# A change to a kernel

A Trainium2 kernel in raw Bass. Each change is traced through the code before it is run; then its result is given, and at the end why.

## The inputs

From the reference program:

~~~python
kernel_name = 'mk_gnn_resnorm_d1_gnn_r8_da2d11'
~~~

The reference program's inputs, by name, type and shape:

~~~text
x: float32 [6250, 128]
src: int32 [100000]
dst: int32 [100000]
L0_gnn_W_msg_1: float32 [128, 128]
L0_gnn_b_msg_1: float32 [128]
L0_gnn_W_msg_2: float32 [128, 128]
L0_gnn_b_msg_2: float32 [128]
L0_gnn_W_msg_3: float32 [128, 128]
L0_gnn_b_msg_3: float32 [128]
L0_gnn_W_att_1: float32 [256, 1]
L0_gnn_b_att_1: float32 [1]
L0_gnn_W_att_2: float32 [256, 1]
L0_gnn_b_att_2: float32 [1]
L0_gnn_W_att_3: float32 [256, 1]
L0_gnn_b_att_3: float32 [1]
L0_gnn_W_c1: float32 [256, 128]
L0_gnn_b_c1: float32 [128]
L0_gnn_W_c2: float32 [128, 128]
L0_gnn_b_c2: float32 [128]
~~~

## The kernel

This version passes the check below. Parts that the changes do not touch are left out, as marked.

~~~python
import itertools
import math
import numpy as np
import concourse.bass as bass
import concourse.mybir as mybir
from contextlib import ExitStack
P = 128
HEADS = 3
WIN = 48
TILES = 2
GROUP = TILES * P
ROW = P + HEADS
CHUNK = 4
COLS = CHUNK * P
# ... lines 15 to 17 left out
PARTS = 3 * HEADS
SUMS = (HEADS + 1) * WIN
CELL = 32
SUMS_AT = 64
FLT_MAX = 3.4028234663852886e38
EPS = 1e-5
HOT = 3
HOT_GROUPS = 94
HOT_WIDTHS = (6, 9, 10)
PAIRS = 2
# ... lines 28 to 34 stand in the diff
    f32, bf16, i32 = mybir.dt.float32, mybir.dt.bfloat16, mybir.dt.int32
    ALU, ACT, AX = mybir.AluOpType, mybir.ActivationFunctionType, mybir.AxisListType.X
    n_nodes = x.shape[0]
    n_blocks = -(-n_nodes // P)
    n_cols = n_blocks * P
    n_pad = -(-max(n_cols, n_nodes + WIN) // 32) * 32
    n_chunks = -(-n_blocks // CHUNK)
    n_groups = -(-n_edges // GROUP)
    n_rows = -(-n_groups // P)
# ... lines 44 to 46 left out
    n_hot = HOT_GROUPS
    hot_nodes = HOT * P
# ... lines 49 to 53 left out
    def width_of(g):
        if g < n_hot:
            return HOT_WIDTHS[g // CELL]
        share = min(1.0, (g // CELL + 1) * CELL / n_groups)
        mean = 2 * GROUP * n_nodes / n_edges * share
        return min(WIN, 4 * -(-int(mean + 12 * share + 2 + 3.99) // 4))
# ... lines 60 to 66 left out
    with ctx:
        def sb(name, shape, dt=f32):
            return ctx.enter_context(nc.sbuf_tensor(name, shape, dt))
        def sem(name):
            return ctx.enter_context(nc.semaphore(name))
        counts_flat = sb("counts", [P, hot_nodes * n_blocks], u16)
        counts = counts_flat[:, :].rearrange("p (b d) -> p b d", b=n_blocks)
        logits_or_x = sb("logits_or_x", [P, max(HEADS * hot_nodes, TWO * COLS)])
# ... lines 75 to 87 stand in the diff
        w_logit = rest_w[:, 4 * P:4 * P + 2 * HEADS]
        bc1 = rest_w[:, 4 * P + 2 * HEADS:4 * P + 2 * HEADS + 1]
        row_b = sb("row_b", [P, 2 * P + HEADS])
        b3_all, bc2_all, b_logit = row_b[:, 0:P], row_b[:, P:2 * P], row_b[:, 2 * P:2 * P + HEADS]
        ident = sb("ident", [P, P])
        columns = sb("columns", [P, WIN])
# ... lines 94 to 100 stand in the diff
        eps_col = sb("eps_col", [P, 1])
        less_col = sb("less_col", [P, 1])
        less_col_i = sb("less_col_i", [P, 1], i32)
        n_hot_w = HEADS * hot_nodes
        FIN = max(6 * COLS, THREE * n_hot_w)
        fin = sb("fin", [P, FIN])
        x_fin = fin[:, 0:2 * COLS].rearrange("p (j i f) -> p j i f", j=2, f=P)
        y_fin = fin[:, 2 * COLS:4 * COLS].rearrange("p (j i f) -> p j i f", j=2, f=P)
        v_fin = fin[:, 4 * COLS:5 * COLS].rearrange("p (i f) -> p i f", f=P)
        hidden = fin[:, 5 * COLS:6 * COLS]
        node_sums = sb("node_sums", [P, 2, CHUNK, HEADS + 1])
        scale = sb("scale", [P, 2, CHUNK, HEADS])
# ... lines 113 to 117 left out
        HOT_RING = 2 * PAIRS * TILES
        n_lo, n_comb = HOT_RING * P // 2, HOT_RING * hot_cols // 2
        hot_lo = fin[:, 0:n_lo].bitcast(bf16).rearrange("p (j c) -> p j c", c=P)
        hot_comb = fin[:, n_lo:n_lo + n_comb].bitcast(bf16).rearrange("p (j c) -> p j c", c=hot_cols)
        at_index = n_lo + n_comb
        lo_t = fin[:, at_index:at_index + n_hot * TILES].rearrange("p (g h) -> p g h", h=TILES)
        at_index += n_hot * TILES
        comb_t = fin[:, at_index:at_index + n_hot * TILES].rearrange("p (g h) -> p g h", h=TILES)
        at_index += n_hot * TILES
        assert at_index >= n_ids
# ... lines 128 to 134 stand in the diff
        hot_wt = fin[:, 0:THREE * n_hot_w].rearrange("p (j k d) -> p j k d", j=THREE, k=HEADS)
        n_out = HOT * HEADS * (P + 1)
        assert n_out <= FIN - 2 * 2 * COLS
        hot_out = fin[:, FIN - n_out:FIN].rearrange("p (h k f) -> p h k f", h=HOT, k=HEADS)
        ids_i = fin[:, 0:n_ids].bitcast(i32).rearrange("p (r e) -> p r e", e=GROUP)
        dst_left = sb("dst_left", [P, n_rows, GROUP])
        src_t = sb("src_t", [P, TILES, n_groups], i32)
        dst_t = sb("dst_t", [P, n_groups, TILES])
        win_col = sb("win_col", [P, n_rows])
        wide = sb("wide", [P, n_rows])
        least = sb("least", [P, 1])
# ... lines 146 to 152 stand in the diff
            for d in dims:
                n *= d
            view = work[:, at:at + n]
            if len(dims) == 2:
                view = view.rearrange("p (a b) -> p a b", a=dims[0])
            if len(dims) == 3:
                view = view.rearrange("p (a b c) -> p a b c", a=dims[0], b=dims[1])
            if len(dims) == 4:
                view = view.rearrange("p (a b c d) -> p a b c d", a=dims[0], b=dims[1], c=dims[2])
            return view, at + n
        bank = [ctx.enter_context(nc.psum_tensor(f"bank{i}", [P, 512], f32)) for i in range(8)]
        h1, at = area(0, 2, COLS)
        h2, at = area(at, 2, COLS)
        rows, at = area(at, 2, CHUNK, ROW)
        T_RING = 5
        x_ring, at = area(at, T_RING, COLS)
# ... lines 169 to 174 stand in the diff
        acc_flat = acc[:, :, :].rearrange("p k n -> p (k n)")
        n_zeros = HEADS * n_pad
        by_pool = 9 * n_zeros // 19
        by_act = -(-(n_zeros - by_pool) // n_chunks)
        by_dve = -(-n_pad // n_chunks)
# ... lines 180 to 182 left out
        s_x = [sem(f"s_x{c}") for c in range(n_chunks)]
# ... lines 184 to 195 left out
        s_tab = [sem(f"s_tab{j}") for j in range(2)]
        s_split = sem("s_split")
        s_qt = [sem(f"s_qt{j}") for j in range(2)]
# ... lines 199 to 204 stand in the diff
                part = parts[:, blocks, j * HEADS:(j + 1) * HEADS]
                chain(dve.tensor_copy(part, value))
                if j < 2:
                    chain(dve.tensor_tensor(part_rest[:, blocks, :], value, part, ALU.subtract))
                    value = part_rest[:, blocks, :]
        def chained(eng, s):
            count = [0]
            def chain(instruction):
                count[0] += 1
                instruction.then_inc(s, 1)
                eng.wait_ge(s, count[0])
            return chain
        def column(v):
            return v.rearrange("(p o) -> p o", o=1)
        with nc.Block() as block:
            @block.sync
            def _(sp):
                def load_x(c):
# ... lines 223 to 225 left out
                    sp.dma_start(x_ring[:, c % T_RING, 0:n], x_t[:, c * COLS:c * COLS + n]).then_inc(s_x[c], 16)
                def store_rows(c):
                    n = nodes_of(c)
                    sp.wait_ge(s_row, c + 1)
                    if n == COLS:
                        to = table[c * COLS:(c + 1) * COLS, :].rearrange("(i p) f -> p i f", p=P)
                        of = rows[:, c % 2, :, :]
                    else:
                        to, of = table[c * COLS:n_nodes, :], rows[0:n, c % 2, 0, :]
                    sp.dma_start(to, of).then_inc(s_tab[c % 2], 16)
                def store_parts(c):
                    nb = blocks_of(c) + (c == n_chunks - 1)
                    at = c * CHUNK
                    sp.wait_ge(s_split, SPLIT_STEPS * (c + 1))
                    sp.dma_start(q_table[at * P:(at + nb) * P, :].rearrange("(i p) q -> p i q", p=P),
                                 parts[:, at:at + nb, :]).then_inc(s_qt[c % 2], 16)
# ... lines 242 to 244 left out
                sp.dma_start(row_b[:, :], b_rows.partition_broadcast(P)).then_inc(s_wu, 16)
# ... lines 246 to 248 left out
                sp.dma_start(src_t[:, :, :], src).then_inc(s_src, 16)
                load_x(4)
                for c in range(n_chunks):
# ... lines 252 to 261 stand in the diff
                act.dma_start(first_w[:, :], w_first).then_inc(s_wa, 16)
                act.wait_ge(s_const, 3)
                for s in range(n_chunks + 3):
                    if s < n_chunks:
# ... lines 266 to 274 left out
                        act.activation(h1[:, c % 2, 0:n], bank[L1_BANKS[c % 2]][:, 0:n], ACT.Relu,
                                       bias=b1[:, 0:1]).then_inc(s_h1, 1)
                    if 0 <= s - 3 < n_chunks:
# ... lines 278 to 280 left out
                        act.activation(rows[0:m, d % 2, 0:nb, 0:P], rows[0:m, d % 2, 0:nb, 0:P],
                                       ACT.Relu).then_inc(s_row, 1)
            @block.vector
            def _(dve):
# ... lines 285 to 292 left out
                for g in range(0, n_rows * P, CELL):
                    of = slice(g % P, g % P + CELL), slice(g // P, g // P + 1)
# ... lines 295 to 298 left out
                for g in range(0, n_hot, CELL):
                    of = slice(g, min(g + CELL, n_hot)), slice(0, 1)
# ... lines 301 to 304 left out
                for s in range(n_chunks + 2):
                    if s < n_chunks:
# ... lines 307 to 312 left out
                        dve.tensor_scalar(h2[:, c % 2, 0:n], bank[L2_BANKS[c % 2]][:, 0:n], b2[:, 0:1], 0.0,
                                          ALU.add, ALU.max).then_inc(s_h2, 1)
# ... lines 315 to 321 stand in the diff
                        dve.wait_ge(s_dst, 1)
                    if 0 <= s - 1 < n_chunks:
# ... lines 324 to 331 left out
                        dve.tensor_tensor(per_node[0:m, mine, 0:HEADS], logits[:, :, HEADS:2 * HEADS],
                                          b_logit[0:m, :].unsqueeze(1).to_broadcast([m, nb, HEADS]),
                                          ALU.add).then_inc(s_pq, 1)
                        dve.tensor_tensor(rows[0:m, d % 2, 0:nb, 0:P],
# ... lines 336 to 338 left out
                                          ALU.add).then_inc(s_msg, 1)
# ... lines 340 to 396 left out
        gath, at = area(0, RING, CHUNK, ROW)
        dist, at2 = area(at, n_rows, GROUP)
        assert at2 <= WORK and n_rows * GROUP // 2 <= CHUNK * ROW
        dist_near = work[:, (RING - 1) * CHUNK * ROW:(RING - 1) * CHUNK * ROW + n_rows * GROUP // 2]
        dist_near = dist_near.bitcast(bf16).rearrange("p (r e) -> p r e", e=GROUP)
        wt, at = area(at, THREE, CHUNK * HEADS * WIN)
        mask, at = area(at, THREE, CHUNK * WIN)
# ... lines 404 to 439 stand in the diff
        finals = [(sum(sizes[:c]), nb) for c, nb in enumerate(sizes)]
        FINAL_EVERY, FINAL_STEPS = (4, 3), 7
        def expected_end(c):
            share = math.sqrt(min(1.0, sum(finals[c]) * P / n_nodes))
            most = share * n_edges + 6 * math.sqrt(share * (1 - share) * n_edges)
# ... lines 445 to 463 left out
        s_left = sem("s_left")
# ... lines 465 to 468 left out
        s_near = [sem(f"s_near{j}") for j in range(NEAR)]
        s_qw = [sem(f"s_qw{j}") for j in range(Q_RING)]
        s_gap = sem("s_gap")
        s_hot = sem("s_hot")
# ... lines 473 to 477 left out
        s_a = sem("s_a")
        s_mask = sem("s_mask")
# ... lines 480 to 485 stand in the diff
        s_hl = sem("s_hl")
        s_hb = [sem(f"s_hb{j}") for j in range(BLOCKS)]
        s_hr = sem("s_hr")
        s_he = sem("s_he")
# ... lines 490 to 495 stand in the diff
        s_sum = sem("s_sum")
        s_acc = sem("s_acc")
        s_xf = [sem(f"s_xf{j}") for j in range(2)]
        s_xg = [sem(f"s_xg{j}") for j in range(2)]
# ... lines 500 to 505 stand in the diff
        s_f2 = sem("s_f2")
        s_fx = sem("s_fx")
# ... lines 508 to 513 left out
        FIRST_BANK, SECOND_BANK, THIRD_BANK = SIDE_BANKS
        def halves(c):
# ... lines 516 to 523 stand in the diff
            b, nb = finals[c]
            whole = min(nb, n_nodes // P - b)
# ... lines 526 to 535 left out
        def final_pe(pe, c, step, summed):
            b, nb = finals[c]
            if step == 0:
                if c == 0:
                    pe.wait_ge(s_wu, 32)
                if summed is not None:
                    if c == 0:
                        pe.wait_ge(s_ha, 2 * HOT)
                    pe.wait_ge(s_acc, summed)
                if c >= 1:
                    pe.wait_ge(s_fv, all_scaled(c - 1))
                for i in range(nb):
                    last = pe.transpose(bank[FIRST_BANK][:, i * 4:(i + 1) * 4],
                                        sums_all[:, (b + i) * P:(b + i + 1) * P],
                                        ident[SUMS_AT:SUMS_AT + 4, SUMS_AT:SUMS_AT + 4])
                last.then_inc(s_ft, 1)
            elif step in (1, 2) and step <= len(halves(c)):
                half = step - 1
                if half >= 1:
                    pe.wait_ge(s_fv, scaled_to(c, half - 1))
                else:
                    pe.wait_ge(s_fs, 3 * c + 1)
                for i in halves(c)[half]:
                    to = bank[(FIRST_BANK, SECOND_BANK)[i % 2]]
                    nodes = slice((b + i) * P, (b + i + 1) * P)
# ... lines 561 to 563 left out
                last.then_inc(s_fu, 1)
            elif step == 3:
# ... lines 566 to 570 left out
                pe.wait_ge(s_fv, all_scaled(c))
# ... lines 572 to 574 left out
                last.then_inc(s_fr, 1)
            elif step == 4:
                pe.wait_ge(s_fh, c + 1)
                for i in range(nb):
                    last = pe.matmul(bank[THIRD_BANK][:, i * P:(i + 1) * P], hidden[:, i * P:(i + 1) * P],
# ... lines 580 to 587 stand in the diff
                if c >= 1:
                    act.wait_ge(s_f2, c)
# ... lines 590 to 596 stand in the diff
        FINAL_Y = 3
        def final_dve(dve, c, step):
            nb, two = finals[c][1], c % 2
            if step == 1:
# ... lines 601 to 603 left out
                if c >= 1:
                    dve.wait_ge(s_fv, all_scaled(c - 1))
                sums = node_sums[:, two, 0:nb, :]
                dve.tensor_scalar_max(sums, bank[FIRST_BANK][:, 0:nb * 4].rearrange(
                    "p (i j) -> p i j", j=4), 1.0).then_inc(s_fs, 1)
                dve.wait_ge(s_xf[two], 16 * pieces_to(c))
                dve.tensor_tensor(x_fin[:, two, 0:nb, :], x_fin[:, two, 0:nb, :],
                                  bc2_all[:, :].unsqueeze(1).to_broadcast([P, nb, P]), ALU.add).then_inc(s_fx, 1)
                dve.wait_ge(s_fs, 3 * c + 1)
                dve.reciprocal(sums, sums).then_inc(s_fs, 1)
                dve.wait_ge(s_fs, 3 * c + 2)
                dve.scalar_tensor_tensor(scale[:, two, 0:nb, :], sums[:, :, 0:HEADS], 1.0 / HEADS,
                                         sums[:, :, HEADS:HEADS + 1].to_broadcast([P, nb, HEADS]),
                                         ALU.mult, ALU.mult).then_inc(s_fs, 1)
# ... lines 618 to 640 stand in the diff
                if c >= 2:
                    dve.wait_ge(s_fo[two], 16 * pieces_to(c - 2))
                dve.tensor_tensor(y_fin[:, two, 0:nb, :], bank[THIRD_BANK][:, 0:nb * P].rearrange(
                    "p (i f) -> p i f", f=P), x_fin[:, two, 0:nb, :], ALU.add).then_inc(s_fy, 1)
# ... lines 645 to 652 left out
            elif step == 6:
                dve.wait_ge(s_fd, c + 1)
                dve.reciprocal(spread[:, two, 0:nb], spread[:, two, 0:nb]).then_inc(s_fi, 1)
# ... lines 656 to 660 left out
        def final_sp(sp):
            def load(c):
                if c >= 2:
                    sp.wait_ge(s_fy, FINAL_Y * (c - 2) + 1)
                    sp.wait_ge(s_fr, c - 1)
# ... lines 666 to 678 left out
        def edge_pass(first):
# ... lines 680 to 698 left out
            def final_steps(i):
                return [(c, i - at) for c, at in enumerate(final_at) if first and 0 <= i - at < FINAL_STEPS]
            n_steps = max(n_units, final_at[-1] + FINAL_STEPS) if first else n_units
            def by_dve(i):
# ... lines 703 to 726 left out
            with nc.Block() as block:
# ... lines 728 to 743 left out
                def _(sp):
# ... lines 745 to 752 left out
                    def load_q(i):
                        if i >= Q_RING:
                            sp.wait_ge(s_q, i - Q_RING + 1)
                        for j, g in enumerate(order[i]):
                            sp.dma_start(q_win[0:WIN, i % Q_RING, j * PARTS:(j + 1) * PARTS],
                                         q_table[bass.ds(window(g), WIN), :]).then_inc(s_qw[i % Q_RING], 16)
# ... lines 759 to 770 left out
                    if first:
                        for k in range(HEADS):
                            for h in range(HOT):
                                at = (k * HOT + h) * P
                                sp.dma_start(column(hot_table[at:at + P]), per_node[:, h, k:k + 1]).then_inc(s_hl, 16)
                    sp.wait_ge(s_nt, 16)
                    for i in range(NEAR):
# ... lines 778 to 790 stand in the diff
                            load_near(i)
# ... lines 792 to 797 stand in the diff
                            sp.wait_ge(s_hm, n_blocks)
                            for c in range(2):
                                load(c)
                        for c, step in final_steps(at):
# ... lines 802 to 805 left out
                    for j in range(NEAR):
                        sp.wait_ge(s_near[j], 16 * len(range(j, n_units, NEAR)))
# ... lines 808 to 812 left out
                def _(pe):
# ... lines 814 to 836 left out
                    def add_edges(i):
                        sums, rows_here, w = bank[SUM_BANKS[i % THREE]], rows_of(i), width(i)
                        pe.wait_ge(s_wt, i + 1)
                        if i >= THREE:
                            pe.wait_ge(s_acc, groups_to(i - THREE))
                        for j in range(len(order[i])):
# ... lines 843 to 847 left out
                            for h in range(TILES):
                                t = j * TILES + h
                                last = pe.matmul(sums[SUMS_AT:SUMS_AT + HEADS + 1, at + HEADS * w:at + HEADS * w + w],
                                                 a_col[:, i % THREE, t, :], mask_of(i)[:, t, :],
# ... lines 852 to 857 stand in the diff
                                pe.wait_ge(s_cadd, g - THREE + 1)
                            if g == LEFT_NEXT:
                                pe.wait_ge(s_left, len(LEFT_STEPS) + 1)
                            for h in range(TILES):
                                t = g * TILES + h
                                pe.wait_ge(s_oh, t + 1)
                                pe.matmul(bank[SIDE_BANKS[g % THREE]][:, 0:n], hot_lo[:, t % HOT_RING, :],
                                          hot_comb[:, t % HOT_RING, 0:n], start=h == 0,
                                          stop=h == TILES - 1).then_inc(s_ct, 1)
                    def hot_edges(b):
                        m = block_nodes(b)
                        rows_here = hot_block[0:m, b % BLOCKS, 0:1 + P]
                        if b == 0:
                            pe.wait_ge(s_cadd, n_hot)
# ... lines 872 to 876 left out
                        for h in range(HOT):
                            for k in range(HEADS):
                                last = pe.matmul(bank[SIDE_BANKS[h]][:, k * (P + 1):(k + 1) * (P + 1)],
                                                 hot_wt[0:m, b % THREE, k, h * P:(h + 1) * P], rows_here,
# ... lines 881 to 887 stand in the diff
                            for k in range(HEADS):
                                pe.transpose(to[:, k * P:(k + 1) * P], hot_out[:, h, k, 1:1 + P], ident[:, :])
                            sums = to[SUMS_AT:SUMS_AT + HEADS + 1, HEADS * P:(HEADS + 1) * P]
                            for d in range(most):
# ... lines 892 to 899 left out
                    for i in range(n_steps):
# ... lines 901 to 906 left out
                        if i == LEFT_PE:
                            pe.wait_ge(s_left, len(LEFT_STEPS))
                            if first:
                                pe.wait_ge(s_cadd, LEFT_FREE)
                            pe.transpose(bank[LEFT_BANK][0:1, 0:P], least[:, :], ident[:, :]).then_inc(s_least, 1)
# ... lines 912 to 918 left out
                def _(act):
                    def hot_logits(b):
                        m = block_nodes(b)
                        here = hot_wt[0:m, b % THREE, :, :]
# ... lines 923 to 926 left out
                        if b >= THREE:
                            act.wait_ge(s_hm, b - THREE + 1)
                        for k in range(HEADS):
                            act.activation(here[:, k, :], hot_ld[0:m, k, :], ACT.Relu,
                                           bias=hot_block[0:m, b % BLOCKS, 1 + P + k:2 + P + k]).then_inc(s_hr, 1)
# ... lines 932 to 938 left out
                    def one_hot(i):
# ... lines 940 to 943 left out
                        if before:
                            act.wait_ge(s_hot, before)
                        act.wait_ge(s_near[i % NEAR], 16 * (i // NEAR + 1))
                        act.activation(gap[0:WIN, 0:n * GROUP], near[:, i % NEAR, 0:n * GROUP], ACT.Abs,
                                       bias=less_col[0:WIN, 0:1]).then_inc(s_gap, 1)
                        act.wait_ge(s_gap, before + 1)
# ... lines 950 to 970 stand in the diff
                            hot_logits(i - HOT_AT)
                        if first and 0 <= i - HOT_AT - 1 < n_blocks:
# ... lines 973 to 980 stand in the diff
                    chain(dve.tensor_reduce(win_col[:, :], dst_left[:, :, :], AX, ALU.min))
                    if first:
                        chain(dve.tensor_tensor(win_col[:, :], win_col[:, :], cap[:, :], ALU.min))
# ... lines 984 to 1005 left out
                    if first:
# ... lines 1007 to 1015 left out
                        for g in range(0, n_hot, CELL):
                            cell, w = slice(g, min(g + CELL, n_hot)), float(width_of(g))
# ... lines 1018 to 1022 left out
                    def one_hots(step):
                        if step >= 2:
                            dve.wait_ge(s_ct, (step - 1) * PAIRS * TILES)
                        groups = range(step * PAIRS, min((step + 1) * PAIRS, n_hot))
                        for g in groups:
# ... lines 1028 to 1035 stand in the diff
                        for g in range(step * PAIRS, min((step + 1) * PAIRS, n_hot)):
                            w = width_of(g)
                            start = hot_window(g)
                            dve.wait_ge(s_ct, (g + 1) * TILES)
                            if g >= 1:
                                dve.wait_ge(s_cadd, g)
                            here = counts[:, :, bass.ds(start, w)]
# ... lines 1043 to 1061 stand in the diff
                        dve.scalar_tensor_tensor(hot_wt[0:m, b % THREE, k, :], bank[EXP_BANK][0:m, 0:hot_nodes],
                                                 FLT_MAX, counts[0:m, b, :], ALU.min, ALU.mult).then_inc(s_hw, 1)
                    def copy_hot():
                        dve.wait_ge(s_hm, n_blocks)
# ... lines 1066 to 1068 left out
                    def add_hot(done):
                        dve.wait_ge(s_acc, done)
                        for h in range(HOT):
# ... lines 1072 to 1078 stand in the diff
                                              of[SUMS_AT:SUMS_AT + HEADS + 1, HEADS * P:(HEADS + 1) * P],
                                              ALU.add).then_inc(s_ha, 1)
                        dve.wait_ge(s_ha, 2 * HOT)
                    def one_hot(i):
                        n = len(order[i])
                        if i >= THREE:
                            dve.wait_ge(s_q, i - THREE + 1)
                        dve.wait_ge(s_near[i % NEAR], 16 * (i // NEAR + 1))
                        dve.tensor_scalar(hot[0:WIN, i % THREE, 0:n * GROUP], near[:, i % NEAR, 0:n * GROUP],
                                          less_col[0:WIN, 0:1], 0.0, ALU.add, ALU.is_equal).then_inc(s_eq, 1)
# ... lines 1089 to 1095 stand in the diff
                                                     ALU.subtract)
                        elif step == 1:
                            last = dve.tensor_tensor(hit[:, :, :], hit[:, :, :],
                                                     wide[:, :].unsqueeze(2).to_broadcast([P, n_rows, GROUP]),
# ... lines 1100 to 1106 left out
                        last.then_inc(s_left, 1)
                    def another_pass():
                        dve.wait_ge(s_least, 1)
                        dve.tensor_reduce(least_all[:, :], bank[LEFT_BANK][0:1, 0:P], AX,
                                          ALU.min).then_inc(s_left, 1)
                        dve.wait_ge(s_left, len(LEFT_STEPS) + 1)
                        if first:
                            dve.scalar_tensor_tensor(more[:, :], least_all[:, :], DONE, late[:, :],
                                                     ALU.is_lt, ALU.max).then_inc(s_left, 1)
                        else:
                            dve.tensor_scalar(more[:, :], least_all[:, :], DONE, None, ALU.is_lt).then_inc(s_left, 1)
# ... lines 1118 to 1128 left out
                    def logits_of(i):
# ... lines 1130 to 1136 left out
                        dve.tensor_tensor(mine, mine, rows_of(i)[:, 0:n, P:ROW], ALU.add).then_inc(s_lg, 1)
                    def weights(i):
                        n, w = n_tiles(i), width(i)
                        dve.wait_ge(s_exp, i + 1)
                        if i >= THREE:
                            dve.wait_ge(s_sum, groups_to(i - THREE))
# ... lines 1143 to 1147 left out
                        dve.tensor_tensor(wt_of(i).rearrange("p t (k w) -> p t k w", w=w),
                                          mask_of(i).unsqueeze(2).to_broadcast([P, n, HEADS, w]),
                                          a_col[:, i % THREE, 0:n, 0:HEADS].unsqueeze(3).to_broadcast(
                                              [P, n, HEADS, w]), ALU.mult).then_inc(s_wt, 1)
                    def add_sums(i):
                        w = width(i)
                        dve.wait_ge(s_sum, groups_to(i))
                        for j, g in enumerate(order[i]):
                            start = window(g)
                            done = groups_to(i) - len(order[i]) + j
                            if done >= 1:
# ... lines 1159 to 1170 stand in the diff
                    logits_of(0)
                    weights(0)
                    for i in range(n_steps):
# ... lines 1174 to 1213 left out
        edge_pass(first=True)
# ... lines 1215 to 1251 left out
def laid_out(v):
    n_edges = v["src"].shape[0]
    n_groups = -(-n_edges // GROUP)
    n_rows = -(-n_groups // P)
# ... lines 1256 to 1259 left out
    columns = lambda names: [v[f"L0_gnn_{name}"].reshape(P, -1) for name in names]
    halves = lambda name: list(v[f"L0_gnn_{name}"].reshape(2, P, -1))
# ... lines 1262 to 1273 left out
def kernel(**inputs):
# ... lines 1275 to 1282 left out
    table = nc.dram_tensor("message_table", (n, ROW), mybir.dt.float32, kind="Internal").ap()
    hot_table = nc.dram_tensor("hot_logits", (HEADS * HOT * P,), mybir.dt.float32, kind="Internal").ap()
# ... lines 1285 to 1292 left out
~~~

## The check

Each version is built for the chip and then run in the instruction-level simulator with its race detector on. The run must end, and the outputs must be finite and agree with the reference within bounds. A version can fail by a data race, a semaphore race, a deadlock, NaN or inf, wrong values, a read of memory that it has not written, or a refusal by the build. The simulator fills memory that was never written with NaN and refuses most reads of bytes that still belong to an earlier tile.

## Change 1, to the kernel above

~~~diff
--- before.py
+++ after.py
@@ -28,7 +28,7 @@
 RING = 9
 TWO, THREE = 2, 3
 AHEAD = 3
-NEAR = 8
+NEAR = 7
 Q_RING = 6
 REGS = 16
 def gnn_program(nc, x, x_t, src, dst, w_first, w_rest, b_rows, table, hot_table, near_table, q_table, out, n_edges):
@@ -75,13 +75,12 @@
         hot_ld = logits_or_x[:, 0:HEADS * hot_nodes].rearrange("p (k d) -> p k d", k=HEADS)
         x_cols = logits_or_x[:, 0:TWO * COLS].rearrange("p (j n) -> p j n", j=TWO)
         cap = sb("cap", [P, n_rows])
-        acc = sb("acc", [P, HEADS, n_pad])
-        shared = sb("shared", [P, n_pad])
-        win_row = shared[32:33, 0:n_rows * P].bitcast(i32)
-        sums_all = shared[SUMS_AT:SUMS_AT + HEADS + 1, :]
-        free = n_rows * P
-        assert free + NEAR * COLS // 2 <= n_pad and n_rows * P <= free
-        near = shared[0:WIN, free:free + NEAR * COLS // 2].bitcast(bf16).rearrange("p (j e) -> p j e", e=COLS)
+        acc = sb("acc", [P, HEADS + 1, n_pad])
+        sums_all = acc[SUMS_AT:SUMS_AT + HEADS + 1, HEADS, :]
+        side = sb("side", [P, NEAR * COLS // 2])
+        near = side[0:WIN, :].bitcast(bf16).rearrange("p (j e) -> p j e", e=COLS)
+        win_row = side[SUMS_AT:SUMS_AT + 1, 0:n_rows * P].bitcast(i32)
+        assert WIN <= SUMS_AT and n_rows * P <= NEAR * COLS // 2
         rest_w = sb("rest_w", [P, 4 * P + 2 * HEADS + 1])
         w3, wc2 = rest_w[:, 0:P], rest_w[:, 3 * P:4 * P]
         wc1 = rest_w[:, P:3 * P].rearrange("p (h f) -> p h f", h=2)
@@ -94,7 +93,6 @@
         hot_cols = max(HOT_WIDTHS) * n_blocks
         columns_i = counts_flat[:, :].bitcast(i32)[:, 0:hot_cols]
         per_node = sb("per_node", [P, n_blocks, HEADS])
-        part_rest = sb("part_rest", [P, n_blocks, HEADS])
         parts = sb("parts", [P, n_blocks + 1, PARTS], bf16)
         zero_col = sb("zero_col", [P, 1])
         one_col = sb("one_col", [P, 1])
@@ -128,7 +126,7 @@
         iota16 = fin[:, at_index:at_index + hot_cols // 2].bitcast(f16)
         assert hot_cols % 2 == 0
         at_index += hot_cols // 2
-        tally = fin[:, at_index:at_index + max(HOT_WIDTHS)]
+        tally_sum = fin[:, at_index:at_index + max(HOT_WIDTHS)]
         at_index += max(HOT_WIDTHS)
         same = fin[:, at_index:at_index + GROUP // 2].bitcast(bf16)
         assert at_index + GROUP // 2 <= FIN
@@ -146,7 +144,7 @@
         least_all = sb("least_all", [1, 1])
         late = sb("late", [1, 1])
         more = sb("more", [1, 1], i32)
-        WORK = 9440
+        WORK = 7868
         work = sb("work", [P, WORK])
         def area(at, *dims):
             n = 1
@@ -169,6 +167,7 @@
         first_w, at = area(at, 2 * P + 2)
         w1, w2 = first_w[:, 0:P], first_w[:, P:2 * P]
         b1, b2 = first_w[:, 2 * P:2 * P + 1], first_w[:, 2 * P + 1:2 * P + 2]
+        part_rest, at = area(at, n_blocks, HEADS)
         assert at <= WORK
         L1_BANKS, L2_BANKS, L3_BANK, LOGIT_BANK = (0, 1), (2, 5), 3, 6
         assert n_hot <= P < n_groups
@@ -199,6 +198,7 @@
         s_dst = sem("s_dst")
         s_counts = sem("s_counts")
         SPLIT_STEPS = 5
+        LAST_PARTS = n_chunks - 3
         def split_parts(dve, chain, blocks):
             value = per_node[:, blocks, 0:HEADS]
             for j in range(3):
@@ -252,10 +252,12 @@
                     if c + T_RING < n_chunks:
                         load_x(c + T_RING)
                     store_rows(c)
+                    if 0 <= c - 1 < LAST_PARTS:
+                        store_parts(c - 1)
+                for c in range(LAST_PARTS, n_chunks):
                     store_parts(c)
                 for j in range(2):
                     sp.wait_ge(s_tab[j], 16 * len(range(j, n_chunks, 2)))
-                    sp.wait_ge(s_qt[j], 16 * len(range(j, n_chunks, 2)))
                 sp.wait_ge(s_src, 16)
             @block.scalar
             def _(act):
@@ -315,7 +317,7 @@
                     if s == 0:
                         dve.wait_ge(s_wu, 32)
                     if s < n_chunks:
-                        dve.memset(sums_all[:, s * by_dve:min((s + 1) * by_dve, n_pad)], 0.0)
+                        dve.memset(acc[:, HEADS, s * by_dve:min((s + 1) * by_dve, n_pad)], 0.0)
                     if s == 3:
                         dve.wait_ge(s_ids, 16)
                         dve.tensor_copy(dst_left[:, :, :], ids_i[:, :, :]).then_inc(s_dst, 1)
@@ -404,36 +406,43 @@
         logit, at = area(at, TWO, CHUNK * HEADS)
         expo, at = area(at, TWO, CHUNK * HEADS)
         a_col, at = area(at, THREE, CHUNK, HEADS + 1)
-        gap, at = area(at, COLS // 2)
-        gap = gap.bitcast(bf16)
-        hot, at = area(at, THREE * COLS // 2)
-        hot = hot.bitcast(bf16).rearrange("p (j e) -> p j e", j=THREE)
-        q_win, at = area(at, Q_RING * TILES * PARTS // 2)
-        q_win = q_win.bitcast(bf16).rearrange("p (j q) -> p j q", j=Q_RING)
+        upper, on = side[SUMS_AT:SUMS_AT + WIN, :], n_rows * P
+        gap = upper[:, on:on + COLS // 2].bitcast(bf16)
+        on += COLS // 2
+        hot = upper[:, on:on + THREE * COLS // 2].bitcast(bf16).rearrange("p (j e) -> p j e", j=THREE)
+        on += THREE * COLS // 2
+        q_win = upper[:, on:on + Q_RING * TILES * PARTS // 2].bitcast(bf16).rearrange("p (j q) -> p j q", j=Q_RING)
+        assert on + Q_RING * TILES * PARTS // 2 <= NEAR * COLS // 2
         most = max(HOT_WIDTHS)
         start_hot, at = area(at, (hot_nodes + most) // 2)
         start_hot = start_hot.bitcast(bf16)
         tally_rows, at = area(at, most * (HEADS + 1) // 2)
         tally_rows = tally_rows.bitcast(bf16).rearrange("p (j k) -> p j k", k=HEADS + 1)
-        hit, at2 = area(at, n_rows, GROUP)
-        assert at2 <= WORK
         at_free = at
+        hit = logits_or_x[:, 0:n_rows * GROUP].rearrange("p (r e) -> p r e", e=GROUP)
+        assert n_rows * GROUP <= HEADS * hot_nodes
         BLOCKS = 4
         hot_block, at = area(at, BLOCKS, 1 + ROW)
         assert at <= WORK
         LOGITS_BANK, SUM_BANKS, EXP_BANK, SIDE_BANKS = 1, (0, 2, 3), 4, (5, 6, 7)
         assert HOT * P <= HEADS * P and (HEADS + 1) * P <= 512
         first_order = [tuple(range(g, min(g + pair, n_groups))) for g in range(n_hot, n_groups, pair)]
-        LEFT_STEPS, LEFT_PE, LEFT_END = (0, 1, 2, 3), 4, 5
+        LEFT_STEPS, LEFT_PE, LEFT_END = (0, 15, 16, 17), 18, 19
         COUNT_STEPS = -(-n_hot // PAIRS)
         HOT_AT = COUNT_STEPS + 2
-        assert LEFT_END < HOT_AT
+        assert LEFT_END < HOT_AT - 4 and LEFT_PE * PAIRS < n_hot
         LEFT_FREE = (LEFT_PE + 1) * PAIRS - THREE + 1
         LEFT_NEXT = (LEFT_PE + 1) * PAIRS
         LEFT_BANK = SIDE_BANKS[LEFT_NEXT % THREE]
         hot_end = HOT_AT + n_blocks + 2
         HOT_ADDED = 3
-        TALLY_STEPS = 2 + sum(width_of(g) for g in range(0, n_hot, CELL))
+        INDEX_STEPS = 5 + len(range(0, n_hot, CELL))
+        edges = [0, CELL, SUMS_AT, n_hot]
+        assert HOT_WIDTHS[0] <= HOT_WIDTHS[1] <= HOT_WIDTHS[2] and SUMS_AT == 2 * CELL
+        tally_parts = [(slice(0, n_hot), d) for d in range(HOT_WIDTHS[0])]
+        tally_parts += [(slice(a, b), d) for j, (a, b) in enumerate(zip(edges, edges[1:]))
+                        for d in range(HOT_WIDTHS[0], HOT_WIDTHS[j])]
+        assert LEFT_STEPS[0] + len(tally_parts) < LEFT_STEPS[1]
         sizes = [CHUNK] * (n_blocks // CHUNK - 1)
         rest = n_blocks - sum(sizes) - 1
         sizes += [rest - rest // 2, rest // 2, 1]
@@ -480,6 +489,8 @@
         s_wt = sem("s_wt")
         s_ix = sem("s_ix")
         s_oh = sem("s_oh")
+        s_lod = sem("s_lod")
+        s_lo = sem("s_lo")
         s_ct = sem("s_ct")
         s_cadd = sem("s_cadd")
         s_ones = sem("s_ones")
@@ -490,6 +501,7 @@
         s_hw = sem("s_hw")
         s_hm = sem("s_hm")
         s_hd = sem("s_hd")
+        s_tally = sem("s_tally")
         s_hc = sem("s_hc")
         s_hp = sem("s_hp")
         s_ha = sem("s_ha")
@@ -500,6 +512,7 @@
         s_ft = sem("s_ft")
         s_fs = sem("s_fs")
         s_fu = sem("s_fu")
+        s_fk = sem("s_fk")
         s_fv = sem("s_fv")
         s_fr = sem("s_fr")
         s_fh = sem("s_fh")
@@ -516,8 +529,9 @@
             return [range(a, min(a + 2, finals[c][1])) for a in range(0, finals[c][1], 2)]
         def halves_to(c, half):
             return sum(len(halves(d)) for d in range(c)) + half + 1
+        ADDED = HEADS - 1
         def scaled_to(c, half):
-            return sum(HEADS * finals[d][1] for d in range(c)) + HEADS * sum(len(b) for b in halves(c)[:half + 1])
+            return sum(ADDED * finals[d][1] for d in range(c)) + ADDED * sum(len(b) for b in halves(c)[:half + 1])
         def all_scaled(c):
             return scaled_to(c, len(halves(c)) - 1)
         def rows_of_final(c, ring, of):
@@ -580,8 +594,18 @@
                                      wc2[:, :], start=True, stop=True)
                 last.then_inc(s_f2, 1)
         def final_act(act, c, step):
-            nb = finals[c][1]
-            if step == 4:
+            nb, two = finals[c][1], c % 2
+            if step in (2, 3) and step - 1 <= len(halves(c)):
+                half = step - 2
+                act.wait_ge(s_fu, halves_to(c, half))
+                if half == 0:
+                    act.wait_ge(s_fs, 3 * (c + 1))
+                    if c >= 1:
+                        act.wait_ge(s_fr, c)
+                for i in halves(c)[half]:
+                    act.activation(v_fin[:, i, :], bank[(FIRST_BANK, SECOND_BANK)[i % 2]][:, 0:P], ACT.Copy,
+                                   scale=scale[:, two, i, 0:1]).then_inc(s_fk, 1)
+            elif step == 4:
                 if c == 0:
                     act.wait_ge(s_wu, 32)
                 act.wait_ge(s_fr, c + 1)
@@ -590,7 +614,6 @@
                 act.activation(hidden[:, 0:nb * P], bank[THIRD_BANK][:, 0:nb * P], ACT.Relu,
                                bias=bc1[:, 0:1]).then_inc(s_fh, 1)
             elif step == 5:
-                two = c % 2
                 act.wait_ge(s_fy, FINAL_Y * (c + 1))
                 act.activation(spread[:, two, 0:nb], moments[:, two, 0:nb, 1], ACT.Sqrt,
                                bias=eps_col[:, 0:1]).then_inc(s_fd, 1)
@@ -618,23 +641,16 @@
             elif step in (2, 3) and step - 1 <= len(halves(c)):
                 half = step - 2
                 blocks = halves(c)[half]
-                dve.wait_ge(s_fu, halves_to(c, half))
-                if half == 0:
-                    dve.wait_ge(s_fs, 3 * (c + 1))
-                    if c >= 1:
-                        dve.wait_ge(s_fr, c)
-                done = scaled_to(c, half) - HEADS * len(blocks)
-                for k in range(HEADS):
-                    if k >= 1:
-                        dve.wait_ge(s_fv, done + k * len(blocks))
+                dve.wait_ge(s_fk, sum(finals[d][1] for d in range(c)) + blocks[-1] + 1)
+                dve.wait_ge(s_fs, 3 * (c + 1))
+                done = scaled_to(c, half) - ADDED * len(blocks)
+                for k in range(1, HEADS):
+                    if k >= 2:
+                        dve.wait_ge(s_fv, done + (k - 1) * len(blocks))
                     for i in blocks:
                         of = bank[(FIRST_BANK, SECOND_BANK)[i % 2]]
-                        here, by = of[:, k * P:(k + 1) * P], scale[:, two, i, k:k + 1]
-                        if k == 0:
-                            dve.tensor_scalar(v_fin[:, i, :], here, by, None, ALU.mult).then_inc(s_fv, 1)
-                        else:
-                            dve.scalar_tensor_tensor(v_fin[:, i, :], here, by, v_fin[:, i, :],
-                                                     ALU.mult, ALU.add).then_inc(s_fv, 1)
+                        dve.scalar_tensor_tensor(v_fin[:, i, :], of[:, k * P:(k + 1) * P], scale[:, two, i, k:k + 1],
+                                                 v_fin[:, i, :], ALU.mult, ALU.add).then_inc(s_fv, 1)
             elif step == 5:
                 dve.wait_ge(s_f2, c + 1)
                 dve.wait_ge(s_fx, c + 1)
@@ -778,13 +794,11 @@
                         load_near(i)
                         if i == 0:
                             sp.wait_ge(s_prep, 5)
+                            if first:
+                                for j in range(2):
+                                    sp.wait_ge(s_qt[j], 16 * len(range(j, n_chunks, 2)))
                         if i < Q_RING - 2:
                             load_q(i)
-                    if first:
-                        sp.wait_ge(s_hl, 16 * HEADS * HOT)
-                        sp.dma_start(hot_ld[:, :, :].rearrange("p k d -> p (k d)"),
-                                     hot_table[:].partition_broadcast(P)).then_inc(s_hl, 16)
-                        sp.wait_ge(s_left, 3)
                     behind = NEAR + AHEAD
                     for i in range(NEAR, n_steps + behind):
                         if i < n_units:
@@ -792,6 +806,11 @@
                         if i - NEAR + Q_RING - 2 < n_units:
                             load_q(i - NEAR + Q_RING - 2)
                         at = i - behind
+                        if first and at == HOT_AT - 4:
+                            sp.wait_ge(s_hl, 16 * HEADS * HOT)
+                            sp.wait_ge(s_left, len(LEFT_STEPS) + 2)
+                            sp.dma_start(hot_ld[:, :, :].rearrange("p k d -> p (k d)"),
+                                         hot_table[:].partition_broadcast(P)).then_inc(s_hl, 16)
                         if first and 0 <= at - HOT_AT + 2 < n_blocks:
                             load_block(at - HOT_AT + 2)
                         if first and at == hot_end:
@@ -852,6 +871,7 @@
                                                  start=h == 0, stop=h == TILES - 1)
                         last.then_inc(s_sum, len(order[i]))
                     def count_edges(step):
+                        pe.wait_ge(s_lo, step + 1)
                         for g in range(step * PAIRS, min((step + 1) * PAIRS, n_hot)):
                             n = width_of(g) * n_blocks
                             if g >= THREE:
@@ -881,7 +901,7 @@
                                                  start=False, stop=b == n_blocks - 1 and k == HEADS - 1)
                         last.then_inc(s_hm, 1)
                     def turn_hot():
-                        pe.wait_ge(s_hd, TALLY_STEPS)
+                        pe.wait_ge(s_hd, 2)
                         for h in range(HOT):
                             pe.wait_ge(s_hc, h + 1)
                             to = bank[SIDE_BANKS[h]]
@@ -950,21 +970,56 @@
                         if i >= THREE:
                             act.wait_ge(s_q, i - THREE + 1)
                         act.activation(hot[0:WIN, i % THREE, 0:n * GROUP], gap[0:WIN, 0:n * GROUP], ACT.Relu,
-                                       bias=one_col[0:WIN, 0:1], scale=-1.0).then_inc(s_hot, 1)
+                                       bias=one_col[SUMS_AT:SUMS_AT + WIN, 0:1], scale=-1.0).then_inc(s_hot, 1)
                     def exps(i):
                         n = n_tiles(i) * HEADS
                         act.wait_ge(s_lg, i + 1)
                         if i >= TWO:
                             act.wait_ge(s_a, i - TWO + 1)
                         act.activation(expo[:, i % TWO, 0:n], logit[:, i % TWO, 0:n], ACT.Exp).then_inc(s_exp, 1)
+                    def low_hots(step):
+                        if step == 0:
+                            act.wait_ge(s_ix, INDEX_STEPS)
+                        if step >= 2:
+                            act.wait_ge(s_ct, (step - 1) * PAIRS * TILES)
+                        groups = range(step * PAIRS, min((step + 1) * PAIRS, n_hot))
+                        for g in groups:
+                            for h in range(TILES):
+                                t = g * TILES + h
+                                act.activation(hot_lo[:, t % HOT_RING, :], iota16[:, 0:P], ACT.Abs,
+                                               bias=lo_t[:, g, h:h + 1], scale=-1.0).then_inc(s_lod, 1)
+                        at, n = groups[0] * TILES % HOT_RING, len(groups) * TILES
+                        act.wait_ge(s_lod, (groups[-1] + 1) * TILES)
+                        here = hot_lo[:, at:at + n, :]
+                        act.activation(here, here, ACT.Relu, bias=one_col[:, 0:1], scale=-1.0).then_inc(s_lo, 1)
+                    def tally(n):
+                        cell, d = tally_parts[n]
+                        if n == 0:
+                            act.wait_ge(s_left, 1)
+                            act.wait_ge(s_hd, 1)
+                        else:
+                            act.wait_ge(s_tally, 2 * n)
+                        act.activation(same[cell, :], hit[cell, 0, :], ACT.Abs, bias=columns[cell, d:d + 1],
+                                       scale=-1.0).then_inc(s_tally, 1)
+                        act.wait_ge(s_tally, 2 * n + 1)
+                        act.activation(same[cell, :], same[cell, :], ACT.Relu, bias=one_col[cell, 0:1], scale=-1.0,
+                                       accum_out=tally_sum[cell, d:d + 1]).then_inc(s_tally, 1)
                     for i in range(AHEAD):
                         one_hot(i)
                     exps(0)
+                    if first:
+                        low_hots(0)
                     for i in range(n_steps):
                         if i + 1 < n_units:
                             exps(i + 1)
+                        if first and i + 1 < COUNT_STEPS:
+                            low_hots(i + 1)
+                        for c, step in final_steps(i):
+                            final_act(act, c, step)
                         if i + AHEAD < n_units:
                             one_hot(i + AHEAD)
+                        if first and 0 <= i - LEFT_STEPS[0] - 1 < len(tally_parts):
+                            tally(i - LEFT_STEPS[0] - 1)
                         if first and 0 <= i - HOT_AT - 1 < n_blocks:
                             hot_exp(i - HOT_AT - 1, 1)
                         if first and 0 <= i - HOT_AT < n_blocks:
@@ -973,8 +1028,6 @@
                             hot_exp(i - HOT_AT - 1, 2)
                         if first and 0 <= i - HOT_AT < n_blocks:
                             hot_exp(i - HOT_AT, 0)
-                        for c, step in final_steps(i):
-                            final_act(act, c, step)
                 @block.vector
                 def _(dve):
                     chain = chained(dve, s_prep)
@@ -1028,8 +1081,6 @@
                             n = width_of(g) * n_blocks
                             for h in range(TILES):
                                 t = g * TILES + h
-                                dve.tensor_scalar(hot_lo[:, t % HOT_RING, :], iota16[:, 0:P],
-                                                  lo_t[:, g, h:h + 1], None, ALU.is_equal)
                                 dve.tensor_scalar(hot_comb[:, t % HOT_RING, 0:n], iota16[:, 0:n],
                                                   comb_t[:, g, h:h + 1], None, ALU.is_equal).then_inc(s_oh, 1)
                     def add_counts(step):
@@ -1043,19 +1094,15 @@
                             dve.tensor_tensor(here, here, bank[SIDE_BANKS[g % THREE]][:, 0:w * n_blocks].rearrange(
                                 "p (b d) -> p b d", d=w), ALU.add).then_inc(s_cadd, 1)
                     def tally_hot():
-                        step = chained(dve, s_hd)
-                        dve.memset(tally[:, :], 0.0)
+                        dve.memset(tally_sum[:, :], 0.0)
                         dve.memset(tally_rows[:, :, :], 0.0)
                         dve.memset(start_hot[:, 0:most], 0.0)
-                        step(dve.tensor_scalar(start_hot[0:n_hot, most:most + hot_nodes], iota16[0:n_hot, 0:hot_nodes],
-                                               win_col[0:n_hot, 0:1], None, ALU.is_equal))
-                        dve.wait_ge(s_left, 1)
-                        for g in range(0, n_hot, CELL):
-                            for d in range(width_of(g)):
-                                cell = slice(g, min(g + CELL, n_hot))
-                                step(dve.tensor_scalar(same[cell, :], hit[cell, 0, :], float(d), None,
-                                                       ALU.is_equal, ALU.add, accum_out=tally[cell, d:d + 1]))
-                        step(dve.tensor_copy(tally_rows[0:n_hot, :, HEADS], tally[0:n_hot, :]))
+                        dve.tensor_scalar(start_hot[0:n_hot, most:most + hot_nodes], iota16[0:n_hot, 0:hot_nodes],
+                                          win_col[0:n_hot, 0:1], None, ALU.is_equal).then_inc(s_hd, 1)
+                    def tally_done():
+                        dve.wait_ge(s_hd, 1)
+                        dve.wait_ge(s_tally, 2 * len(tally_parts))
+                        dve.tensor_copy(tally_rows[0:n_hot, :, HEADS], tally_sum[0:n_hot, :]).then_inc(s_hd, 1)
                     def hot_weights(b, k):
                         m, n = block_nodes(b), HEADS * b + k
                         dve.wait_ge(s_he, n + 1)
@@ -1072,7 +1119,7 @@
                             nodes = slice(h * P, (h + 1) * P)
                             dve.wait_ge(s_hp, h + 1)
                             of = bank[SIDE_BANKS[h]]
-                            dve.tensor_tensor(acc[:, :, nodes], acc[:, :, nodes],
+                            dve.tensor_tensor(acc[:, 0:HEADS, nodes], acc[:, 0:HEADS, nodes],
                                               of[:, 0:HEADS * P].rearrange("p (k d) -> p k d", k=HEADS),
                                               ALU.add).then_inc(s_ha, 1)
                             dve.tensor_tensor(sums_all[:, nodes], sums_all[:, nodes],
@@ -1089,7 +1136,7 @@
                     def left(step):
                         dve.wait_ge(s_left, step)
                         if first and step == 1:
-                            dve.wait_ge(s_hd, TALLY_STEPS)
+                            tally_done()
                         if step == 0:
                             last = dve.tensor_tensor(hit[:, :, :], dst_left[:, :, :],
                                                      win_col[:, :].unsqueeze(2).to_broadcast([P, n_rows, GROUP]),
@@ -1159,12 +1206,8 @@
                                 dve.wait_ge(s_acc, done)
                             of, at = bank[SUM_BANKS[i % THREE]], j * SUMS
                             here = acc[:, :, bass.ds(start, w)]
-                            dve.tensor_tensor(here, here, of[:, at:at + HEADS * w].rearrange(
-                                "p (k w) -> p k w", w=w), ALU.add)
-                            here = sums_all[:, bass.ds(start, w)]
-                            dve.tensor_tensor(here, here,
-                                              of[SUMS_AT:SUMS_AT + HEADS + 1, at + HEADS * w:at + HEADS * w + w],
-                                              ALU.add).then_inc(s_acc, 1)
+                            dve.tensor_tensor(here, here, of[:, at:at + (HEADS + 1) * w].rearrange(
+                                "p (k w) -> p k w", w=w), ALU.add).then_inc(s_acc, 1)
                     masks(0)
                     if first:
                         one_hots(0)
~~~

### Trace

1. Inventory.
- NEAR 8→7.
- `shared` goes. `acc` gains plane HEADS, and `side` holds near, win_row, gap, hot and q_win.
- `part_rest` moves into work. `tally` becomes `tally_sum`. WORK is 7868.
- SP stores parts one chunk later, and the s_qt wait moves to the edge pass.
- The memset covers `acc[:, HEADS]`.
- `hit` moves onto `logits_or_x`. LEFT_STEPS, LEFT_PE and LEFT_END change. INDEX_STEPS and tally_parts are new.
- New semaphores: s_lod, s_lo, s_tally, s_fk.
- The k=0 scaling of the finals goes to ACT.
- SP loads hot_ld at HOT_AT-4.
- PE waits s_lo, and turn_hot waits s_hd 2.
- ACT gains low_hots and tally, and final_act is called earlier.
- DVE loses the hot_lo compare and the tally compares. add_sums becomes one add.

2. Does work fit? Edge pass: gath 9·4·131=4716, wt 1728→6444, mask 576→7020, logit and expo 24 each→7068, a_col 48→7116, start_hot 197→7313, tally_rows 20→7333, hot_block 528→7861, at most 7868. Prologue: 2048+1048+2560+258=5914 plus 3·n_blocks. hot_cols≤512 gives n_blocks≤51, so at most 6067. Both fit. SBUF grows by 7168-6288 bytes less 12·n_blocks, which is small; the total cannot be formed.

3. Does side overlap itself? It has 1792 columns. near is on partitions 0–47. The upper part is on 64–111: win_row in 0:n_rows·128, then 256+768+54=1078 columns. `n_rows * GROUP <= HEADS * hot_nodes` (1152) gives n_rows≤4, so the end is at most 1590. All are disjoint.

4. Operand partitions. hot and q_win, the natural pair for the q matmul, both start at 64 with 48 rows, so the row tiles match. ACT reads near and less_col at 0 and writes gap at 64. The second activation reads gap at 64 with `one_col[SUMS_AT:SUMS_AT + WIN, 0:1]`, also at 64. The DVE one_hot has near and its scalar both at 0. The q matmul lines themselves are left out.

5. Is the new plane initialised? `dve.memset(acc[:, HEADS, ...])` covers all partitions up to n_pad over n_chunks trips. The other zeroing is bounded by n_zeros=HEADS·n_pad; its clamp is left out.

6. add_sums reads `of[:, at:at + (HEADS + 1) * w]` on 128 partitions, but the sums matmul writes only 64–67 of the last w columns. Are the others NaN? The largest extent is 2·192=384 columns. Banks 0, 2 and 3 are L1, L2 and L3 banks, filled over 128 partitions and 512 columns by full chunks in the prologue. The Trainium skill's PSUM page says first_mm clears bits and leaves data, so these cells hold finite leftovers. They land in acc plane 3 outside partitions 64–67. The finals transpose only `sums_all`, four partitions, and add_hot uses `acc[:, 0:HEADS, nodes]`. The junk is never consumed.

7. Parts and q_table. Loop c stores c-1 while c-1<n_chunks-3, and the tail stores the last three, so each is stored once. SP waits both s_qt totals at i==0 before load_q(0). parts has its own tensor, so a DMA in flight past the block reads stable bytes.

8. hit against hot_ld. s_left counts four left steps plus two from another_pass, six in all. `sp.wait_ge(s_left, len(LEFT_STEPS) + 2)` is that six, before hot_ld is loaded over hit. ACT reads of hit end before tally_done, which precedes left(1). The first load_block comes at HOT_AT-2, later still, and hot_block no longer aliases hit.

9. Can that wait hang? COUNT_STEPS=47, HOT_AT=49, so SP waits at at=45, with near loaded through unit 55. The DVE needs only about step 19. No cycle.

10. LEFT bank: LEFT_PE=18, LEFT_FREE=36, LEFT_NEXT=38, and 38%3=2, bank 7. Its last count was g=35, added when s_cadd is 36. Count g=38 waits s_left 5. The relation is that of 4, 8, 10. The DVE dispatch that maps a step to left(...) is left out.

11. tally. The parts are 6 full, 3 for 32:64 and 4 for 64:94, 13 in all, below step 15. tally(0) waits s_left 1 and s_hd 1. tally(12) runs at i=13 and brings s_tally to 26, which tally_done awaits. Each pair waits 2n and 2n+1. relu(1-|d-hit|) is one only at equality. Integers at least 1 stay at least 1 after bf16 rounding, and the accumulator output is fp32. Columns past a cell's width keep the memset zero, ordered by s_hd 1. This needs columns[:, d]=d, whose fill is left out.

12. low_hots. Step 0 fills slots 0–3, step 1 fills 4–7. Step 2 waits s_ct 4, all reads of step 0. Step 46 covers t=184..187, slots 0–3, after s_ct 180. The Relu waits s_lod (groups[-1]+1)·2. PE waits s_lo step+1, and ACT reaches 47. Values are 0..127, exact in bf16. The first read waits s_ix 5+3=8; the producing chain is mostly left out, so the count cannot be confirmed.

13. Does that ring form a cycle? ACT at i makes low(i+1) after count(i-1). PE count(i) needs low(i), made one trip earlier. exps(i+1) needs logits from hot(i+1), also made earlier. It is acyclic.

14. hot_wt later covers same, tally_sum and iota16. The DVE is strict FIFO and its later s_cadd increments follow tally_done's copy. The waits at the head of hot_logits are left out.

15. Finals. ACT waits s_fu, s_fs 3(c+1) and s_fr c, then increments s_fk per block. For c=0, half 0, DVE waits s_fk 2; k=1 gives s_fv 2, k=2 waits 2 and ends at 4=scaled_to(0,0). Half 1 matmuls wait 4, so neither ACT nor DVE still reads those banks. ACT and DVE never read one bank together, since DVE waits for the whole half's s_fk. The last final, nb=1, uses one half and counts 2.

16. Does moving final_act up block anything? ACT step 5 waits for DVE step 5 of the same trip, which needs PE step 4 and exps(i+1), already issued. one_hot(i+3) feeds later trips only. In DVE and ACT, step 5 of c precedes step 2 of c+1 alike. No loop.

17. Weighing. No printed line gives a fault. Residual risks are the s_ix count of 8 (a hang if too high) and the left dispatch. The riskiest new access is add_sums' full-partition read of PSUM, closed by the prologue's full writes of banks 0, 2 and 3 and by consumers restricted to partitions 64–67. The forecast is a pass.

Verdict before the run: it passes the check (chance of passing: 79 in 100).

### Result

The version passed the check. It also gave the right result on a Trainium2 chip.

## Why change 1 passed

A near version read memory that it had not written, or went out of bounds:

~~~text
RuntimeError: Attempt to read data for psum tensor bank6 (id: 7) accessed memory that's partially uninitialized
~~~

From that version to this one:

~~~diff
--- before.py
+++ after.py
@@ -426,5 +426,5 @@
         assert at <= WORK
         LOGITS_BANK, SUM_BANKS, EXP_BANK, SIDE_BANKS = 1, (0, 2, 3), 4, (5, 6, 7)
-        assert HOT * P <= HEADS * P and (HEADS + 1) * P == 512
+        assert HOT * P <= HEADS * P and (HEADS + 1) * P <= 512
         first_order = [tuple(range(g, min(g + pair, n_groups))) for g in range(n_hot, n_groups, pair)]
         LEFT_STEPS, LEFT_PE, LEFT_END = (0, 15, 16, 17), 18, 19
@@ -555,5 +555,5 @@
                 if summed is not None:
                     if c == 0:
-                        pe.wait_ge(s_ha, HOT)
+                        pe.wait_ge(s_ha, 2 * HOT)
                     pe.wait_ge(s_acc, summed)
                 if c >= 1:
@@ -1120,8 +1120,11 @@
                             dve.wait_ge(s_hp, h + 1)
                             of = bank[SIDE_BANKS[h]]
-                            dve.tensor_tensor(acc[:, :, nodes], acc[:, :, nodes],
-                                              of[:, :].rearrange("p (k d) -> p k d", k=HEADS + 1),
+                            dve.tensor_tensor(acc[:, 0:HEADS, nodes], acc[:, 0:HEADS, nodes],
+                                              of[:, 0:HEADS * P].rearrange("p (k d) -> p k d", k=HEADS),
                                               ALU.add).then_inc(s_ha, 1)
-                        dve.wait_ge(s_ha, HOT)
+                            dve.tensor_tensor(sums_all[:, nodes], sums_all[:, nodes],
+                                              of[SUMS_AT:SUMS_AT + HEADS + 1, HEADS * P:(HEADS + 1) * P],
+                                              ALU.add).then_inc(s_ha, 1)
+                        dve.wait_ge(s_ha, 2 * HOT)
                     def one_hot(i):
                         n = len(order[i])
~~~

The sharpest risk in this change is a full-partition read of PSUM where only `SUMS_AT:SUMS_AT + HEADS + 1` was written. In `add_hot` the version reads `of[:, 0:HEADS * P]` on all partitions, and for the sums columns only `of[SUMS_AT:SUMS_AT + HEADS + 1, HEADS * P:(HEADS + 1) * P]`.

The near version read `of[:, :]`, all 512 columns on all partitions. Columns 384 to 511 of a `SIDE_BANKS` bank are written there in turn_hot only on partitions 64 to 67. Bank 6 was `LOGIT_BANK` in the prologue, count_edges writes at most `width_of(g) * n_blocks` columns, and hot_edges writes `HEADS * (P + 1)`, columns 0 to 386, so nothing printed fills all 512 columns on all partitions. The message names bank6 as partially uninitialized. Bank 5, an L2 bank written in full, comes first in the loop and was not the bank named.

The same widening in `add_sums` is safe in the simulator: it reads `of[:, at:at + (HEADS + 1) * w]` in banks 0, 2 and 3, which were L1, L2 and L3 banks. The leftovers go to partitions of acc plane 3 outside `sums_all`, which nothing printed consumes.

The rule, from the checker's message: in this kernel, where each bank is one tensor throughout, every PSUM cell read must have been written; most reads of bytes that still belong to an earlier tile are refused too. That the prologue fills bank 3 whole is likely; its matmul lines are left out.

The trace in hindsight. Step 6 decided it: it found the widened read of PSUM and named both the prologue writes and the restricted consumers. It did not put the same question to `add_hot`, where the near version broke; it quoted `acc[:, 0:HEADS, nodes]` only as a consumer.

Recounted: work 7861 of 7868, side 1590 of 1792, 13 tally parts, s_tally 26, 47 count steps, s_left 6.

Step 6's fill of bank 3, step 10's left dispatch, step 11's `columns` fill, step 12's s_ix count of 8 and step 14's waits rest on left-out lines. The pass settles, for the simulator, that s_ix reaches its count and that the widened read meets no unwritten cell; the chip run gave the right result.

To carry over. When an engine's read of a PSUM bank is widened from a few partitions to all 128, check for each bank it can name who wrote every column on every partition before, and that the extra results are never consumed.
